# A change to a kernel

A Trainium2 kernel in raw Bass. Each change is traced through the code before it is run; then its result is given, and at the end why.

## The inputs

From the reference program:

~~~python
kernel_name = 'mk_perceiver_d2_seqx_r2_0c2e60'
~~~

The reference program's inputs, by name, type and shape:

~~~text
x: float32 [4, 128, 512]
ctx_1024: float32 [4, 2048, 512]
L0_xattn_Wq: float32 [512, 512]
L0_xattn_bq: float32 [512]
L0_xattn_Wk: float32 [512, 512]
L0_xattn_bk: float32 [512]
L0_xattn_Wv: float32 [512, 512]
L0_xattn_bv: float32 [512]
L0_xattn_Wo: float32 [512, 512]
L0_xattn_bo: float32 [512]
L0_attn_W_in: float32 [2320, 512]
L0_attn_conv_w: float32 [1280, 4]
L0_attn_conv_b: float32 [1280]
L0_attn_dt_bias: float32 [16]
L0_attn_A_log: float32 [16]
L0_attn_D_param: float32 [16]
L0_attn_norm_w: float32 [1024]
L0_attn_W_out: float32 [512, 1024]
L0_ffn_gate_w: float32 [8, 512]
L0_ffn_gate_b: float32 [8]
L0_ffn_expert_bias: float32 [8]
L0_ffn_w1: float32 [8, 512, 2048]
L0_ffn_b1: float32 [8, 2048]
L0_ffn_w2: float32 [8, 2048, 512]
L0_ffn_b2: float32 [8, 512]
L1_xattn_w_q: float32 [512, 512]
L1_xattn_b_q: float32 [512]
L1_xattn_w_kv: float32 [512, 1024]
L1_xattn_b_kv: float32 [1024]
L1_xattn_w_out: float32 [512, 512]
L1_xattn_b_out: float32 [512]
L1_attn_Wq: float32 [512, 512]
L1_attn_bq: float32 [512]
L1_attn_Wk: float32 [512, 512]
L1_attn_bk: float32 [512]
L1_attn_Wv: float32 [512, 512]
L1_attn_bv: float32 [512]
L1_attn_Wo: float32 [512, 512]
L1_attn_bo: float32 [512]
L1_ffn_gate_w: float32 [8, 512]
L1_ffn_w_gate: float32 [8, 256, 512]
L1_ffn_w_up: float32 [8, 256, 512]
L1_ffn_w_down: float32 [8, 512, 256]
~~~

## The kernel

This version passes the check below. Parts that the changes do not touch are left out, as marked.

~~~python
from contextlib import ExitStack
import math
import concourse.bass as bass
from concourse import mybir
F32 = mybir.dt.float32
ALU = mybir.AluOpType
ACT = mybir.ActivationFunctionType
AX = mybir.AxisListType
P = 128
B = 4
T = B * P
D = 512
KD = D // P
# ... lines 14 to 17 left out
H = 16
DK = D // H
G = H // 4
# ... lines 21 to 25 left out
E = 8
# ... lines 27 to 29 left out
MORE = (T - 1) // P
TILES = E + MORE
# ... lines 32 to 51 left out
class Tiles:
    def __init__(self, sems, plan, banks=8):
        self.ready, self.read = sems[0], {"act": sems[1], "dve": sems[2]}
        self.banks = banks
        self.number, self.reader, self.count = {}, {}, {}
# ... lines 57 to 65 left out
    def wait_free(self, pe, key):
        n = self.number[key] - self.banks
        if n >= 0:
            old = self.keys[n]
            pe.wait_ge(self.read[self.reader[old]], self.count[old])
    def wait_ready(self, eng, key):
        eng.wait_ge(self.ready, self.number[key] + 1)
    def wait_read(self, eng, key):
        eng.wait_ge(self.read[self.reader[key]], self.count[key])
    def signal(self, key):
        return self.read[self.reader[key]]
def build(nc, a, out):
    ctx = ExitStack()
    with ctx:
        def sb(name, shape):
            return ctx.enter_context(nc.sbuf_tensor(name, shape, F32))
        def sem(name):
            return ctx.enter_context(nc.semaphore(name))
        F32R = mybir.dt.float32r
        def overlay(name, at, shape, dt=F32):
            size = 4 * math.prod(shape[1:])
            assert at + size <= OVERLAY, name
            return nc.alloc_sbuf_tensor_at(name, shape, dt, offset=overlay_at + at)
        X = sb("X", [P, B, D])
        xn = sb("xn", [P, B, D])
# ... lines 91 to 93 left out
        ident = sb("ident", [P, P])
# ... lines 95 to 99 left out
        topv = sb("topv", [P, 4, B])
# ... lines 101 to 112 left out
        KB = 1024
# ... lines 114 to 138 left out
        count = overlay("count", 178 * KB, [P, P])
        ones = overlay("ones", 178 * KB + 512, [P, P])
        own = overlay("own", 179 * KB, [P, 8])
        route = overlay("route", 180 * KB, [P, 8, 2 * E])
        rank = overlay("rank", 181 * KB, [P, 2, B, E])
        slot = overlay("slot", 182 * KB, [P, B])
        expert = overlay("expert", 182 * KB + 64, [P, 4])
        expert_int = overlay("expert_int", 182 * KB + 96, [P, 4], mybir.dt.int32)
        def part(at, *shape, dt_p=P):
            n = math.prod(shape)
            assert at * 512 + n <= ARENA, (at, shape)
            v = arena[0:dt_p, at * 512:at * 512 + n]
            if len(shape) == 2:
                v = v.rearrange("p (a b) -> p a b", a=shape[0])
            if len(shape) == 3:
                v = v.rearrange("p (a b c) -> p a b c", a=shape[0], b=shape[1])
            return v
        w_zdt = part(0, KD, DI + H)
        w_xbc = part(9, KD, CB * P)
        w_out = part(19, DI // P, D)
        wo0 = part(27, KD, D)
        pre = part(27, CB, B * (P + TAPS - 1))
        conv = part(38, CB, T)
        zsil = part(48, B, DI)
        sig = part(56, 4, D)
        dtx = part(0, B, DI)
        xD = part(9, B, DI)
        seg = part(27, 4, 4 * P)
        decay = part(31, 4, 4 * P)
        GT = part(35, B, P)
        gated = part(48, B, DI)
        gT = part(38, DI // P, T)
        xtok = part(60, B, DI)
        sqj = part(36, DI)
        NW = 4
        w1q = [overlay(f"w1q{n}", 4 * n * (KD * FQ + 8), [P, KD * FQ + 4])[:] for n in range(NW)]
        w2q = [part(at, 4, D) for at in (27, 31, 56, 60)]
        hT = [part(36 + n, 4, P) for n in range(2)]
        xg = part(38, KD, P)
        pick = part(39, B, P)
        put = overlay("put", 40 * 2 * KB, [P, T], F32R)
        y_hi = overlay("y_hi", 41 * 2 * KB, [P, D], F32R)
# ... lines 181 to 186 stand in the diff
        wqB, wkB, wvB, woB = (part(4 * n, KD, D) for n in range(4))
        qT = part(25, G, T)
        kT = part(29, G, T)
        vt = part(33, B, D)
        pr = [part(at, 4, 4 * P) for at in (56, 41)]
        prT = part(60, 4, 4 * P)
        causal_r = overlay("causal_r", 47 * 2 * KB, [P, 4 * P], F32R)
        ident_r = overlay("ident_r", 179 * KB + 512, [P, P], F32R)
        wg = [part(at, KD, I1) for at in (17, 48)]
        wu = [part(at, KD, I1) for at in (19, 50)]
        wd = [part(at, IB, D) for at in (21, 52)]
        sgF = part(25, IB, P)
        huF = part(26, IB, P)
        ps = ctx.enter_context(nc.psum_tensor("ps", [P, 8, 512], F32))
# ... lines 201 to 209 left out
        dve_step = sem("dve_step")
# ... lines 211 to 220 left out
        w_split = sem("w_split")
# ... lines 222 to 260 left out
        w2_loaded = [sem(f"w2_loaded{n}") for n in range(NW)]
        b2_loaded = sem("b2_loaded")
# ... lines 263 to 268 stand in the diff
        gathered = [sem("gathered0"), sem("gathered1")]
        xg_ready = [sem("xg_ready0"), sem("xg_ready1")]
# ... lines 271 to 274 left out
        y_written = [sem("y_written0"), sem("y_written1")]
        combined = [sem("combined0"), sem("combined1")]
# ... lines 277 to 292 left out
        down_done = sem("down_done")
# ... lines 294 to 314 left out
        tiles2 = Tiles(s2, plan2)
# ... lines 316 to 331 left out
        tiles3 = Tiles(s3, plan3)
# ... lines 333 to 344 left out
        def kv_bank(tile):
            return tile % 8 if isinstance(tile, int) and tile < PROLOGUE else 7
        block = ctx.enter_context(nc.Block())
        @block.sync
        def _(sp):
            def wait_in_loop(semaphore, value):
                sp.wait_ge(semaphore, value)
                sp.sem_inc(sp_waited, 1)
            sp.dma_start(X[:], a["x"].rearrange("b p d -> p b d")).then_inc(x_loaded, 16)
            sp.dma_start(cols[:], a["cols"]).then_inc(consts_loaded, 16)
            sp.dma_start(bv0[:], a["bv0"]).then_inc(consts_loaded, 16)
            sp.dma_start(wq0[:], a["wq0"]).then_inc(w0_loaded, 16)
            sp.dma_start(w_raw[:], a["w_kv0"]).then_inc(w_loaded, 16)
            for j in range(NZB):
                sp.dma_start(ctx_raw[:, j], a["ctxT"][0, j]).then_inc(ctx_loaded[j], 16)
            def move_k(k, g, j):
                wait_in_loop(k_read, k + 1)
                for r in range(4):
                    sp.dma_start(K_rows[g % 2][j * DK:(j + 1) * DK, r], K_tile[j % 2][r * DK:(r + 1) * DK])\
                      .then_inc(k_moved[j], 16)
            for j in range(NZB):
# ... lines 366 to 371 stand in the diff
                    if 8 <= i < 8 + NZB:
                        j = i - 8
                        wait_in_loop(kv_tile, b * 2 * H + (PROLOGUE + tiles_before(i) + 1))
                        sp.dma_start(ctx_raw[:, j], a["ctxT"][bass.ds(b + 1, 1), j].rearrange("o p k z -> (o p) k z"))\
# ... lines 376 to 378 left out
            sp.wait_ge(kv_tile, PROLOGUE + 2 * H * B - 12)
            for j in range(NZB):
                sp.wait_ge(k_moved[j], 64 * B * G)
            sp.dma_start(wo0, a["wo0"]).then_inc(wo0_loaded, 16)
            for dst, src in ((w_xbc, "w_xbc"), (w_zdt, "w_zdt"), (w_out, "w_out")):
                sp.dma_start(dst, a[src]).then_inc(wB_loaded, 16)
            sp.wait_ge(o_written, B * G + 2)
            sp.dma_start(rows[:], a["rows"]).then_inc(rows_loaded, 16)
            def quarter_loads(e, q):
                sp.dma_start(w1q[q], a["w1"][bass.ds(e, 1), q].rearrange("o p f -> (o p) f"))\
                  .then_inc(w1_loaded[q], 16)
                sp.dma_start(w2q[q], a["w2"][bass.ds(e, 1), q].rearrange("o p k f -> (o p) k f"))\
                  .then_inc(w2_loaded[q], 16)
            sp.wait_ge(gated_ready, B)
            for q in range(4):
                quarter_loads(0, q)
            sp.wait_ge(tiles2.read["dve"], tiles2.count[("mo", B - 1)])
# ... lines 396 to 411 stand in the diff
            sp.wait_ge(tiles3.ready, tiles3.number[("o3", B - 1)] + 1)
            def small_loads(n, e):
# ... lines 414 to 433 stand in the diff
                pool.affine_select(out=m, in_=m, compare_op=keep, fill=fill, base=0, pattern=pattern,
                                   channel_multiplier=channel).then_inc(made, 1)
            near_diagonal(ident[:], 0.0, ALU.not_equal, 1.0, [[-1, P]], 1, consts_made, 1)
# ... lines 437 to 443 left out
            for r in range(1, 4):
                first = ident[:, 0:DK] if r == 1 else fold[:]
                pool.tensor_tensor(fold[:], first, ident[:, r * DK:(r + 1) * DK], ALU.add).then_inc(fold_made, 1)
                pool.wait_ge(fold_made, r)
            def queries(n, batch, g, splits):
                if not (isinstance(n, int) and n < 2):
                    pool.wait_ge(scores_ready, n * 8 - 8)
                pool.wait_ge(ctx_split, splits)
                for r in range(4):
                    d = slice(r * DK, (r + 1) * DK)
                    own = xn[d, batch, g * P:(g + 1) * P] if isinstance(batch, int) else \
                        xn[d, bass.ds(batch, 1), g * P:(g + 1) * P].rearrange("p o t -> p (o t)")
                    for j in range(NZB):
                        ins = pool.tensor_copy(q_rows[g % 2][j * DK:(j + 1) * DK, r], own)
                    ins.then_inc(q_copied, 1)
                    pool.wait_ge(q_copied, n * 4 + (r + 1))
                pool.sem_inc(q_ready, 1)
# ... lines 461 to 467 left out
                split_context(n, n)
            for m in range(G):
# ... lines 470 to 475 stand in the diff
                for half in range(2):
                    for n in range(half * NZB, (half + 1) * NZB):
# ... lines 478 to 486 left out
            pool.iota(count[:], [[1, P]], base=0, channel_multiplier=0, allow_small_or_imprecise_dtypes=True)\
                .then_inc(masks_made, 1)
            pool.iota(own[:], [[0, 8]], base=0, channel_multiplier=1, allow_small_or_imprecise_dtypes=True)\
# ... lines 490 to 494 left out
            for b in range(B):
                tiles2.wait_read(pool, ("xt", b, 1))
                pool.tensor_tensor(xD[:, b], xtok[:, b], row("d_param"), ALU.mult).then_inc(xD_ready, 1)
            tiles2.wait_ready(pool, ("gt", B - 1))
# ... lines 499 to 504 stand in the diff
                    b, r = n // 4, n % 4
                    pool.wait_ge(sm_factor, base + n + 1)
# ... lines 507 to 512 stand in the diff
            def step(ins):
                steps[0] += 1
                ins.then_inc(act_step, 1)
                act.wait_ge(act_step, steps[0])
# ... lines 517 to 533 left out
            def k_tile(n, tile, g, j):
# ... lines 535 to 537 left out
                elif not (isinstance(n, int) and n == 0):
# ... lines 539 to 632 left out
            act.sem_inc(sq_ready, 1)
# ... lines 634 to 645 left out
            def tile_tokens(l, t):
                act.wait_ge(gathered[l], t + 1)
# ... lines 648 to 658 left out
            act.wait_ge(combined[0], TILES + 1)
# ... lines 660 to 713 left out
            act.activation(topv[:, 1], topv[:, 0], ACT.Sigmoid).then_inc(choice_ready, 1)
# ... lines 715 to 725 left out
            act.wait_ge(combined[1], TILES + 1)
# ... lines 727 to 729 left out
        def _(dve):
            steps = [0]
            def step(ins):
                steps[0] += 1
                ins.then_inc(dve_step, 1)
                dve.wait_ge(dve_step, steps[0])
            def last_step(ins):
                steps[0] += 1
                ins.then_inc(dve_step, 1)
# ... lines 739 to 744 left out
            def layernorm(n, with_stats=True):
# ... lines 746 to 754 left out
                dve.tensor_scalar(small[:, 0], mv[:, :, 1], EPS, None, ALU.add).then_inc(var_ready[n], 1)
                dve.wait_ge(std_ready[n], 1)
                rsqrt(small[:, 0], small[:, 1], small[:, 2])
                for b in range(B):
                    dve.tensor_scalar(xn[:, b], X[:, b], mv[:, b, 0:1], small[:, 1, b:b + 1],
                                      ALU.subtract, ALU.mult).then_inc(xn_ready[n], 1)
# ... lines 761 to 777 left out
            for n in range(2):
                dve.wait_ge(w_hi_made, n + 1)
                dve.tensor_tensor(w_lo[:, n], w_raw[:, n], w_hi[:, n].bitcast(F32), ALU.subtract).then_inc(w_split, 1)
            dve.wait_ge(consts_loaded, 32)
            def context_sum(batch, n):
# ... lines 783 to 786 left out
                dve.tensor_reduce(dst, ctx_raw[:, j, k], AX.X, ALU.add).then_inc(ctx_summed, 1)
            for n in range(2 * NZB):
                context_sum(0, n)
            for m in range(G):
                tiles1.wait_ready(dve, ("q0", m))
                dve.tensor_scalar(xn[:, :, m * P:(m + 1) * P],
                                  ps[:, tiles1.bank(("q0", m))].rearrange("p (b t) -> p b t", b=B), col("bq0", m), QSCALE,
                                  ALU.add, ALU.mult).then_inc(tiles1.read["dve"], 1)
            tiles1.wait_read(dve, ("q0", G - 1))
            def v_tile(tile, v, pair):
                dve.wait_ge(kv_tile, tile + 1)
                dve.tensor_tensor(V[pair][:, 2 * v:2 * v + 2], ps[:, kv_bank(tile)].rearrange("p (c d) -> p c d", c=2),
                                  bv0[:, pair * 2 * P:(pair + 1) * 2 * P].unsqueeze(1).to_broadcast([P, 2, 2 * P]),
                                  ALU.add).then_inc(v_read, 1)
            def maxima(s, i):
                for c in range(2):
                    dve.wait_ge(scores_ready, 2 * s + c + 1)
                    ins = dve.tensor_reduce(negmax[:, i % 2, 1 + c:2 + c], ps[:, 2 * c:2 * c + 2], AX.XY, ALU.max)
                ins.then_inc(max_part, 1)
                dve.wait_ge(max_part, s + 1)
                dve.tensor_scalar(negmax[:, i % 2, 0:1], negmax[:, i % 2, 1:2], negmax[:, i % 2, 2:3], -1.0,
                                  ALU.max, ALU.mult).then_inc(max_ready, 1)
# ... lines 809 to 812 left out
            def row_factors(n, g):
                def own(ins, k):
                    ins.then_inc(norm_step, 1)
                    dve.wait_ge(norm_step, n * 3 + k)
                own(dve.tensor_tensor(osum[:, 0], rsum[:, g % 2, :, 0], rsum[:, g % 2, :, 1], ALU.add), 1)
                own(dve.tensor_scalar(osum[:, 1], osum[:, 0], 1e-10, None, ALU.add), 2)
                own(dve.reciprocal(osum[:, 2], osum[:, 1]), 3)
            def group_output(n, g, batch):
                dve.wait_ge(folded, n * 4 + 4)
                dst = xn[:, batch, g * P:(g + 1) * P] if isinstance(batch, int) else \
                    xn[:, bass.ds(batch, 1), g * P:(g + 1) * P].rearrange("p o t -> p (o t)")
                dve.tensor_tensor(dst.rearrange("p (h d) -> p h d", h=4),
                                  ps[:, 6, g % 2 * P:(g % 2 + 1) * P].rearrange("p (h d) -> p h d", h=4),
# ... lines 826 to 835 stand in the diff
                    context_sum(b + 1, 2 * (i - 10) + 1)
                if before:
# ... lines 838 to 850 left out
            with dve.Fori(0, B - 1) as b:
                for i in range(2, H + 2):
                    head(b * H + i, i, b * 2 * H + (PROLOGUE + tiles_before(i)), b)
            for i in range(2, H + 2):
                head((B - 1) * H + i, i, (B - 1) * 2 * H + PROLOGUE + tiles_before(i), B - 1, before=i <= H,
                     scores=i < H, project=i < H - G, values=i < 8, more_context=False)
# ... lines 857 to 861 left out
            def silu(m):
                dve.wait_ge(conv_sig, m + 1)
                dve.tensor_tensor(conv[:, m], conv[:, m], sig[:, m % 4], ALU.mult).then_inc(conv_ready, 1)
            for m in range(CB):
                cm = conv[:, m].rearrange("p (b t) -> p b t", b=B)
                tiles2.wait_read(dve, ("xbc", m))
                step(dve.tensor_scalar(cm, preb[:, m, :, 0:P], col("conv_w", m * TAPS), col("conv_b", m),
                                       ALU.mult, ALU.add))
# ... lines 870 to 878 left out
            for b in range(B):
                tiles2.wait_ready(dve, ("dt", b))
                dve.tensor_tensor(dts[:, 0, b * H:(b + 1) * H], ps[:, tiles2.bank(("dt", b)), 0:H],
                                  row("dt_bias"), ALU.add).then_inc(tiles2.read["dve"], 1)
# ... lines 883 to 886 left out
            dve.tensor_scalar(dts[:, 3], dts[:, 2], 1.0, None, ALU.add).then_inc(dt_in, 1)
# ... lines 888 to 901 left out
            for n, (b, f) in enumerate([(b, f) for b in range(B) for f in range(2)]):
                dve.wait_ge(z_sig, n + 1)
                dve.tensor_tensor(zsil[:, b, f * 512:(f + 1) * 512], ps[:, tiles2.bank(("z", b, f))],
                                  sig[:, n % 4], ALU.mult).then_inc(tiles2.read["dve"], 1)
            def segments(n):
# ... lines 907 to 910 left out
                dve.tensor_tensor(seg[:, n % 4].rearrange("p (h j) -> p h j", h=4),
                                  later[:].unsqueeze(1).to_broadcast([P, 4, P]),
                                  dts[:, 9, o:o + 4].unsqueeze(2).to_broadcast([P, 4, P]),
                                  ALU.mult).then_inc(seg_ready, 1)
# ... lines 915 to 920 left out
            def dt_x(b):
                tiles2.wait_read(dve, ("xt", b, 1))
                dve.tensor_tensor(dtx[:, b].rearrange("p (h d) -> p h d", h=H),
                                  xtok[:, b].rearrange("p (h d) -> p h d", h=H),
                                  dts[:, 8, b * H:(b + 1) * H].unsqueeze(2).to_broadcast([P, H, HD]),
                                  ALU.mult).then_inc(dtx_ready, 1)
# ... lines 927 to 934 left out
            for b in range(B):
# ... lines 936 to 948 left out
                dve.tensor_tensor(gated[:, b], xD[:, b], zsil[:, b], ALU.mult).then_inc(gated_ready, 1)
            dve.wait_ge(sq_ready, 1)
            dve.tensor_scalar(small[:, 5], small[:, 4], 1.0 / DI, EPS, ALU.mult, ALU.add).then_inc(dt_in, 1)
            dve.wait_ge(sq_ready, 2)
            rsqrt(small[:, 5], small[:, 6], small[:, 7])
            for b in range(B):
                dve.scalar_tensor_tensor(gated[:, b], gated[:, b], small[:, 6, b:b + 1], row("norm_w"),
                                         ALU.mult, ALU.mult).then_inc(gated_ready, 1)
            add_output(tiles2, "mo")
            layernorm(2, with_stats=False)
            def gating(tiles, st, bias):
                for b in range(B):
                    tiles.wait_ready(dve, (st, b))
                    o = slice(b * E, (b + 1) * E)
                    src = ps[:, tiles.bank((st, b)), 0:E]
                    if bias:
                        ins = dve.tensor_tensor(gat[:, 0, o], src, row("gate_b"), ALU.add)
                    else:
                        ins = dve.tensor_copy(gat[:, 0, o], src)
                    ins.then_inc(tiles.read["dve"], 1)
                tiles.wait_read(dve, (st, B - 1))
                if bias:
                    for b in range(B):
                        o = slice(b * E, (b + 1) * E)
                        ins = dve.tensor_tensor(gat[:, 0, o], gat[:, 0, o], row("expert_b"), ALU.add)
# ... lines 974 to 976 left out
                step(dve.tensor_reduce(topv[:, 0], view(0), AX.X, ALU.max))
                step(dve.tensor_tensor(view(2), view(0), topv[:, 0].unsqueeze(2).to_broadcast([P, B, E]),
                                       ALU.is_equal))
                step(dve.tensor_tensor(view(3), view(2), ramp8[:].unsqueeze(1).to_broadcast([P, B, E]), ALU.mult))
                step(dve.tensor_reduce(topv[:, 2], view(3), AX.X, ALU.max))
                step(dve.tensor_tensor(view(1), view(3), topv[:, 2].unsqueeze(2).to_broadcast([P, B, E]),
                                       ALU.is_equal))
# ... lines 984 to 989 stand in the diff
                def by_batch(v):
                    return v.unsqueeze(1).to_broadcast([P, B, E])
# ... lines 992 to 994 left out
                step(dve.tensor_scalar(extra, tokens, float(P), None, ALU.is_gt))
                for m in range(2, MORE + 1):
                    step(dve.scalar_tensor_tensor(extra, tokens, float(m * P), extra, ALU.is_gt, ALU.add))
                step(dve.tensor_copy(route[:, 2, E:2 * E], extra))
                for at, d in ((2, 1), (3, 2), (2, 4)):
                    step(dve.tensor_tensor(route[:, 5 - at, E:2 * E], route[:, at, E:2 * E],
                                           route[:, at, E - d:2 * E - d], ALU.add))
                upto = route[:, 3, E:2 * E]
                v = route[:, 5:5 + MORE, 0:E]
                step(dve.tensor_tensor(v, upto.unsqueeze(1).to_broadcast([P, MORE, E]),
                                       count[:, 0:MORE].unsqueeze(2).to_broadcast([P, MORE, E]), ALU.is_le))
                step(dve.tensor_reduce(expert[:, 0:MORE], v, AX.X, ALU.add))
# ... lines 1007 to 1009 left out
                step(dve.scalar_tensor_tensor(jump, jump, -1.0, ramp8[:], ALU.add, ALU.add))
                step(dve.tensor_scalar(rank[:, 0], R, float(P), None, ALU.is_gt))
                step(dve.tensor_tensor(rank[:, 0], rank[:, 0], by_batch(jump), ALU.mult))
                step(dve.tensor_tensor(rank[:, 0], rank[:, 0], by_batch(ramp8[:]), ALU.subtract))
                dve.scalar_tensor_tensor(rank[:, 1], rank[:, 0], float(P), R, ALU.mult, ALU.add)\
                   .then_inc(tiles.read["dve"], 1)
                tiles.wait_read(dve, "rank")
# ... lines 1017 to 1029 stand in the diff
            def first_tile(tiles, l):
                pick_tile(l)
                tiles.wait_ready(dve, "slot_row")
# ... lines 1033 to 1060 stand in the diff
                layernorm(norm, with_stats=(st == "3"))
                for m in range(G):
                    tiles3.wait_ready(dve, ("q" + st, m))
                    dve.tensor_scalar(qT[:, m], ps[:, tiles3.bank(("q" + st, m))], col(qbias, m),
                                      1.0 if st == "3" else QSCALE, ALU.add, ALU.mult)\
# ... lines 1066 to 1068 left out
                for b in range(B):
                    tiles3.wait_ready(dve, ("v" + st, b))
                    dve.tensor_tensor(vt[:, b], ps[:, tiles3.bank(("v" + st, b))], row(vbias), ALU.add)\
                       .then_inc(tiles3.read["dve"], 1)
                def score_max(b, r):
# ... lines 1074 to 1078 left out
                    dve.tensor_scalar(row_max[:, 1, n % 4], row_max[:, 0, n % 4], -1.0, None, ALU.mult)\
                       .then_inc(sm_max, 1)
                def score_sum(b, r):
                    tiles3.wait_read(dve, ("s" + st, b, r))
                    o = slice(r * 4, (r + 1) * 4)
                    step(dve.tensor_reduce(sums[:, b % 2, 0, o], S4(pr[b % 2][:, r])[:, :, 0 if st == "3" else 1:],
                                           AX.X, ALU.add))
                    if st == "3":
                        dve.reciprocal(scale[:, b % 2, o], sums[:, b % 2, 0, o]).then_inc(sm_factor, 1)
                def factors(b):
                    some, t, u = (sums[:, b % 2, i] for i in range(3))
                    first = pr[b % 2].rearrange("p r (g z) -> p (r g) z", g=G)[:, :, 0]
                    step(dve.tensor_tensor(t, some, first, ALU.add))
                    step(dve.reciprocal(t, t))
                    step(dve.tensor_tensor(u, some, t, ALU.mult))
                    step(dve.tensor_scalar(u, u, 1e-9, None, ALU.max))
                    step(dve.reciprocal(u, u))
                    step(dve.tensor_scalar(t, t, SM, None, ALU.mult))
                    step(dve.scalar_tensor_tensor(scale[:, b % 2], u, 1.0, t, ALU.add, ALU.mult))
                    dve.tensor_tensor(first, first, t, ALU.mult).then_inc(sm_factor, 4)
# ... lines 1099 to 1112 left out
            dve.sem_inc(choice_ready, 1)
            dve.wait_ge(choice_ready, 2)
# ... lines 1115 to 1121 stand in the diff
                   .then_inc(hu_step, 1)
                dve.wait_ge(hu_step, t + 1)
# ... lines 1124 to 1131 stand in the diff
                    small_expert(i * 2 + n)
            small_expert(TILES - 1)
            for b in range(1, B, 2):
                dve.tensor_copy(X[:, b], ps[:, 4 + b]).then_inc(out_copied[1], 1)
        @block.tensor
        def _(pe):
            def turn(tiles, st, src, wait):
                for b in range(B):
                    wait(b)
                    tiles.wait_free(pe, (st, "turn", b))
                    for k in range(KD):
                        ins = pe.transpose(ps[:, tiles.bank((st, "turn", b)), k * P:(k + 1) * P],
                                           src[:, b, k * P:(k + 1) * P], ident[:])
# ... lines 1145 to 1151 left out
            def by_token(tiles, key, xT, b, w, lo, hi, chunks=KD):
                tiles.wait_free(pe, key)
                for k in range(chunks):
                    ins = pe.matmul(ps[:, tiles.bank(key), 0:hi - lo], xT[:, k, b * P:(b + 1) * P], w[:, k, lo:hi],
                                    start=(k == 0), stop=(k == chunks - 1))
                ins.then_inc(tiles.ready, 1)
            pe.sem_inc(probs_ready, 2)
            pe.sem_inc(turned, 4)
            pe.sem_inc(probsT_read["act"], 1)
            pe.sem_inc(probsT_read["dve"], 1)
# ... lines 1162 to 1170 stand in the diff
            turn(tiles1, "n0", xn, lambda b: pe.wait_ge(xn_ready[0], b + 1))
            tiles1.wait_read(pe, ("n0", "turn", B - 1))
# ... lines 1173 to 1180 left out
            def wait_v(count):
                if not (isinstance(count, int) and count == 0):
                    pe.wait_ge(v_read, count)
# ... lines 1184 to 1268 left out
            pe.wait_ge(w_split, 2)
# ... lines 1270 to 1295 left out
            turn(tiles2, "a0", xn, lambda b: pe.wait_ge(o_written, B * G + 2))
# ... lines 1297 to 1300 left out
            turn(tiles2, "n1", xn, lambda b: pe.wait_ge(xn_ready[1], b + 1))
# ... lines 1302 to 1343 left out
            for b in range(B):
                pe.wait_ge(gated_ready, B + b + 1)
                for f in range(2):
                    key = ("gturn", b, f)
                    tiles2.wait_free(pe, key)
                    for c in range(4):
                        ins = pe.transpose(ps[:, tiles2.bank(key), c * P:(c + 1) * P],
                                           gated[:, b, (4 * f + c) * P:(4 * f + c + 1) * P], ident[:])
                    ins.then_inc(tiles2.ready, 1)
            for b in range(B):
                tiles2.wait_read(pe, ("gturn", b, 1))
                by_token(tiles2, ("mo", b), gT, b, w_out, 0, D, chunks=DI // P)
            turn(tiles2, "n2", xn, lambda b: pe.wait_ge(xn_ready[2], b + 1))
# ... lines 1357 to 1371 left out
            for b in range(B):
                ins = pe.transpose(ps[0:E, tiles2.bank("oneT"), b * P:(b + 1) * P], onehot[:, b], ident[:])
            ins.then_inc(tiles2.ready, 1)
            def slot_product(tiles, l):
                pe.wait_ge(diag_ready[l], 1)
                tiles.wait_free(pe, "slot_row")
# ... lines 1378 to 1393 stand in the diff
                        ins = pe.matmul(ps[:, 4 + b], put[:, b * P:(b + 1) * P], y[:], start=False, stop=False,
                                        skip_group_check=True)
                ins.then_inc(combined[l], 1)
# ... lines 1397 to 1404 left out
            def project(t, q):
                pe.wait_ge(w2_loaded[q], t * 16 + 16)
                pe.wait_ge(h_written, t * 4 + q + 5)
                if q == 0:
                    pe.wait_ge(y_written[0], t + 1)
                for m in range(4):
                    ins = pe.matmul(ps[:, 2], hT[q % 2][:, m], w2q[q][:, m],
                                    start=(q == 0 and m == 0), stop=(q == 3 and m == 3))
# ... lines 1413 to 1419 stand in the diff
                pe.matmul(ps[:, 4 + b], onehotT[:, b * P:(b + 1) * P], b2, start=False, stop=True)
            with pe.Fori(0, TILES) as t:
                pe.wait_ge(xg_ready[0], t + 1)
                hidden(t, 0)
# ... lines 1424 to 1432 stand in the diff
                tiles3.wait_read(pe, ("n" + st, "turn", B - 1))
                pe.wait_ge(*((wD_loaded, 5 * 16) if st == "3" else (wE_loaded, 4 * 16)))
# ... lines 1435 to 1438 left out
                for b in range(B):
                    by_token(tiles3, ("v" + st, b), kvT, b, wv, 0, D)
# ... lines 1441 to 1450 left out
                def scores(b):
# ... lines 1452 to 1484 left out
                def output(b):
# ... lines 1486 to 1488 left out
                    by_token(tiles3, ("o" + st, b), xnT, b, wo, 0, D)
                if st == "3":
                    pe.wait_ge(mask_rounded, 2)
                scores(0)
                scores(1)
                for b in range(B):
                    turns(b)
                    values(b)
                    if b + 2 < B:
                        scores(b + 2)
# ... lines 1499 to 1503 left out
            turn(tiles3, "n5", xn, lambda b: pe.wait_ge(xn_ready[5], b + 1))
            tiles3.wait_read(pe, ("n5", "turn", B - 1))
            g1 = cols[:, COL["gate1"][0]:COL["gate1"][1]].rearrange("p (k e) -> p k e", k=KD)
            for b in range(B):
# ... lines 1508 to 1514 stand in the diff
                pe.wait_ge(wF_loaded[n], i * 48 + 48)
                pe.wait_ge(xg_ready[1], t + 1)
                pe.wait_ge(hu_ready, t + 1)
                for bank, w in ((0, wg[n]), (1, wu[n])):
                    for m in range(IB):
                        for k in range(KD):
# ... lines 1521 to 1538 stand in the diff
    i, o = w.shape
    return w.reshape(i // 128, 128, o).transpose(1, 0, 2)
def kernel(**inputs):
# ... lines 1542 to 1550 left out
    arrays = {
# ... lines 1552 to 1555 left out
        "w_kv0": np.stack([_chunks(v[n].T) for n in ("L0_xattn_Wk", "L0_xattn_Wv")], axis=1),
        "bv0": np.broadcast_to(v["L0_xattn_bv"], (P, D)),
        "wo0": _chunks(v["L0_xattn_Wo"].T),
        "w_xbc": _chunks(w_in[:, d_xbc:d_dt]),
        "w_zdt": _chunks(np.concatenate([w_in[:, :DI], w_in[:, d_dt:]], axis=1)),
        "w_out": _chunks(v["L0_attn_W_out"].T),
        "w1": np.concatenate([v["L0_ffn_w1"].reshape(E, KD, P, 4, FQ).transpose(0, 3, 2, 1, 4).reshape(E, 4, P, KD * FQ),
                              v["L0_ffn_b1"].reshape(E, 4, 4, P).transpose(0, 1, 3, 2)], axis=3),
        "w2": v["L0_ffn_w2"].reshape(E, 4, 4, P, D).transpose(0, 1, 3, 2, 4),
        "b2": v["L0_ffn_b2"],
        "wqA": _chunks(v["L1_xattn_w_q"]), "wkA": _chunks(kvw[:, :D]), "wvA": _chunks(kvw[:, D:]),
# ... lines 1567 to 1592 left out
~~~

## The check

Each version is built for the chip and then run in the instruction-level simulator with its race detector on. The run must end, and the outputs must be finite and agree with the reference within bounds. A version can fail by a data race, a semaphore race, a deadlock, NaN or inf, wrong values, a read of memory that it has not written, or a refusal by the build. The simulator fills memory that was never written with NaN and refuses most reads of bytes that still belong to an earlier tile.

## Change 1, to the kernel above

~~~diff
--- before.py
+++ after.py
@@ -181,6 +181,10 @@
         y_lo = overlay("y_lo", 46 * 2 * KB, [P, D], F32R)
         slot_row = part(42, T)
         slot_diag = part(43, B, P)
+        rows_in = part(43, D)
+        zeros = overlay("zeros", 84 * KB, [P, D])
+        slot_int = overlay("slot_int", 182 * KB + 128, [P, B], mybir.dt.int32)
+        tokens_at = [nc.dram_tensor(f"tokens_at{n}", ((TILES + 1) * P, D), F32, kind="Internal").ap() for n in range(2)]
         b2 = part(44, D, dt_p=E)
         onehotT = part(45, T, dt_p=E)
         wqA, wkA, wvA, woA, ctx_head = (part(at, KD, D) for at in (17, 21, 48, 52, 64))
@@ -263,6 +267,11 @@
         onehot_ready = [sem("onehot_ready0"), sem("onehot_ready1")]
         experts_known = [sem("experts_known0"), sem("experts_known1")]
         diag_ready = [sem("diag_ready0"), sem("diag_ready1")]
+        zeros_made = sem("zeros_made")
+        zeros_stored = sem("zeros_stored")
+        slot_known = [sem("slot_known0"), sem("slot_known1")]
+        scattered = [sem("scattered0"), sem("scattered1")]
+        rows_in_loaded = [sem("rows_in_loaded0"), sem("rows_in_loaded1")]
         pick_ready = [sem("pick_ready0"), sem("pick_ready1")]
         put_ready = [sem("put_ready0"), sem("put_ready1")]
         tile_step = [sem("tile_step0"), sem("tile_step1")]
@@ -366,6 +375,10 @@
                 move_k(j, 0, j)
             for i in range(2):
                 move_k(NZB + i, 1, i)
+            sp.wait_ge(zeros_made, 1)
+            for to in tokens_at:
+                for t in range(TILES + 1):
+                    sp.dma_start(to[t * P:(t + 1) * P], zeros[:]).then_inc(zeros_stored, 16)
             with sp.Fori(0, B - 1) as b:
                 for i in range(2, H + 2):
                     move_k(b * H + (NZB + i), (i // 4 + 1) % G, i % 4)
@@ -396,16 +409,25 @@
             sp.dma_start(b2, a["b2"]).then_inc(b2_loaded, 16)
             for dst, src in ((ctx_head, "ctx_head"), (wqA, "wqA"), (wkA, "wkA"), (wvA, "wvA"), (woA, "woA")):
                 sp.dma_start(dst, a[src]).then_inc(wD_loaded, 16)
+            def token_rows(l, t):
+                wait_in_loop(gathered[l], t)
+                src = tokens_at[l].rearrange("(t p) d -> t p d", p=P)
+                src = src[t] if isinstance(t, int) else src[bass.ds(t, 1)].rearrange("o p d -> (o p) d")
+                sp.dma_start(rows_in, src).then_inc(rows_in_loaded[l], 16)
             def tile_loads(t, e):
+                token_rows(0, t)
                 for q in range(4):
                     wait_in_loop(h_written, t * 4 + q + 1)
                     wait_in_loop(quarter_done, t * 4 + q + 1)
                     quarter_loads(e, q)
+            sp.wait_ge(scattered[0], 16 * B)
+            tiles2.wait_read(sp, "slot_row")
             with sp.Fori(1, E) as t:
                 tile_loads(t, t)
             sp.wait_ge(experts_known[0], 1)
             with sp.Fori(E, TILES) as t:
                 tile_loads(t, sp.value_load(expert_int[0:1, bass.ds(t - E, 1)], min_val=0, max_val=E - 1))
+            token_rows(0, TILES)
             sp.wait_ge(h_written, 4 * TILES + 4)
             for dst, src in ((wqB, "wqB"), (wkB, "wkB"), (wvB, "wvB"), (woB, "woB")):
                 sp.dma_start(dst, a[src]).then_inc(wE_loaded, 16)
@@ -414,20 +436,35 @@
                 for dst, src in ((wg[n], "wg"), (wu[n], "wu"), (wd[n], "wd")):
                     sp.dma_start(dst, a[src][bass.ds(e, 1)].rearrange("o p k f -> (o p) k f"))\
                       .then_inc(wF_loaded[n], 16)
-            with sp.Fori(0, E // 2) as i:
+            for n in range(2):
+                sp.wait_ge(down_done, n + 1)
+                small_loads(n, n)
+            sp.wait_ge(scattered[1], 16 * B)
+            tiles3.wait_read(sp, "slot_row")
+            token_rows(1, 1)
+            with sp.Fori(1, E // 2) as i:
                 for n in range(2):
+                    token_rows(1, i * 2 + n)
                     wait_in_loop(down_done, i * 2 + n + 1)
                     small_loads(n, i * 2 + n)
             sp.wait_ge(experts_known[1], 1)
             for t in range(E, TILES):
+                token_rows(1, t)
                 sp.wait_ge(down_done, t + 1)
                 small_loads(t % 2, sp.value_load(expert_int[0:1, t - E:t - E + 1], min_val=0, max_val=E - 1))
+            token_rows(1, TILES)
             for b in range(B):
                 sp.wait_ge(out_copied[b % 2], b // 2 + 1)
                 sp.dma_start(out[b], X[:, b]).then_inc(stored, 16)
             sp.wait_ge(stored, B * 16)
         @block.gpsimd
         def _(pool):
+            def scatter_tokens(l):
+                pool.wait_ge(zeros_stored, 2 * (TILES + 1) * 16)
+                pool.wait_ge(slot_known[l], 1)
+                for b in range(B):
+                    pool.indirect_dma_start(tokens_at[l], bass.IndirectOffsetOnAxis(ap=slot_int[:, b:b + 1], axis=0),
+                                            xn[:, b], None).then_inc(scattered[l], 16)
             def near_diagonal(m, start, keep, fill, pattern, channel, made, count):
                 pool.memset(m, start).then_inc(made, 1)
                 pool.wait_ge(made, count)
@@ -470,6 +507,9 @@
                 tiles1.wait_read(pool, ("q0", m))
             queries(0, 0, 0, 2 * NZB)
             queries(1, 0, 1, 2 * NZB)
+            pool.wait_ge(w_split, 2)
+            pool.memset(zeros[:], 0.0).then_inc(zeros_made, 1)
+            pool.wait_ge(zeros_made, 1)
             with pool.Fori(0, B - 1) as b:
                 queries(b * G + 2, b, 2, b * 2 * NZB + 2 * NZB)
                 queries(b * G + 3, b, 3, b * 2 * NZB + 2 * NZB)
@@ -499,6 +539,7 @@
             pool.wait_ge(masks_made, 9)
             pool.tensor_copy(causal_r[:], causal[:].rearrange("p r z -> p (r z)")).then_inc(mask_rounded, 1)
             pool.tensor_copy(ident_r[:], ident[:]).then_inc(mask_rounded, 1)
+            scatter_tokens(0)
             for st in ("3", "4"):
                 base, first = (0, 0) if st == "3" else (4 * B, 1)
                 for n in range(4 * B):
@@ -507,6 +548,7 @@
                     v = pr[b % 2][:, r].rearrange("p (g z) -> p g z", g=G)[:, :, first:]
                     pool.tensor_tensor(v, v, scale[:, b % 2, r * 4:(r + 1) * 4].unsqueeze(2).to_broadcast([P, G, P - first]),
                                        ALU.mult).then_inc(sm_scaled, 1)
+            scatter_tokens(1)
         @block.scalar
         def _(act):
             steps = [0]
@@ -826,10 +868,10 @@
                                   osum[:, 2].unsqueeze(2).to_broadcast([P, 4, DK]), ALU.mult).then_inc(o_written, 1)
             def head(s, i, tile, b=None, before=True, partial=True, scores=True, project=True, values=True,
                      more_context=True):
+                if scores:
+                    maxima(s, i)
                 if partial and i % 4 == 1:
                     group_output(b * G + (i // 4 - 1), i // 4 - 1, b)
-                if scores:
-                    maxima(s, i)
                 if before:
                     probs_read(s - 1, 1)
                 if more_context and 10 <= i <= 13:
@@ -984,6 +1026,10 @@
             gating(tiles2, "gate0", True)
             def route_tokens(tiles, l):
                 dve.tensor_copy(onehot[:].rearrange("p b e -> p (b e)"), gat[:, 1]).then_inc(onehot_ready[l], 1)
+                if l:
+                    for b in range(B):
+                        ins = dve.tensor_scalar(xn[:, b], xn[:, b], topv[:, 1, b:b + 1], None, ALU.mult)
+                    last_step(ins)
                 bank = tiles.bank("rank")
                 R = ps[:, bank, 0:B * E].rearrange("p (b e) -> p b e", b=B)
                 tokens, extra, jump = route[:, 0, 0:E], route[:, 1, 0:E], route[:, 4, 0:E]
@@ -1017,13 +1063,14 @@
                 step(dve.tensor_tensor(rank[:, 0], rank[:, 1], onehot[:], ALU.mult))
                 step(dve.tensor_reduce(slot[:], rank[:, 0], AX.X, ALU.add))
                 step(dve.tensor_scalar(slot[:], slot[:], E * P - 1.0, None, ALU.add))
+                dve.wait_ge(dve_step, steps[0])
+                dve.tensor_copy(slot_int[:], slot[:]).then_inc(slot_known[l], 1)
                 dve.tensor_tensor(slot_diag, ident[:].unsqueeze(1).to_broadcast([P, B, P]),
                                   slot[:].unsqueeze(2).to_broadcast([P, B, P]), ALU.mult).then_inc(diag_ready[l], 1)
             route_tokens(tiles2, 0)
             def pick_tile(l):
                 for b in range(B):
-                    ins = dve.tensor_scalar(pick[:, b], count[:], slot[:, b:b + 1], topv[:, 1, b:b + 1] if l else None,
-                                            ALU.is_equal, *((ALU.mult,) if l else ()))
+                    ins = dve.tensor_scalar(pick[:, b], count[:], slot[:, b:b + 1], None, ALU.is_equal)
                 ins.then_inc(pick_ready[l], 1)
             def put_tile(l):
                 dve.tensor_scalar(put[:], slot_row, own[:, 0:1], None, ALU.is_equal).then_inc(put_ready[l], 1)
@@ -1033,28 +1080,25 @@
                 dve.tensor_copy(slot_row, ps[:, tiles.bank("slot_row")]).then_inc(tiles.read["dve"], 1)
                 tiles.wait_read(dve, "slot_row")
                 put_tile(l)
-            def next_pick(l, t):
-                dve.wait_ge(gathered[l], t + 1)
-                dve.wait_ge(pick_ready[l], t + 1)
-                dve.tensor_scalar(slot[:], slot[:], -float(P), None, ALU.add).then_inc(tile_step[l], 1)
-                dve.wait_ge(tile_step[l], t * 2 + 1)
-                pick_tile(l)
+            def next_put(l, t):
+                dve.wait_ge(combined[l], t + 1)
+                dve.tensor_scalar(own[:, 0:1], own[:, 0:1], float(P), None, ALU.add).then_inc(tile_step[l], 1)
+                dve.wait_ge(tile_step[l], t + 1)
+                put_tile(l)
             def tile_output(l, t):
-                dve.wait_ge(combined[l], t + 1)
                 dve.tensor_copy(y_hi[:], ps[:, 2]).then_inc(y_rounded[l], 1)
                 dve.wait_ge(y_rounded[l], t + 1)
                 dve.tensor_tensor(y_lo[:], ps[:, 2], y_hi[:].bitcast(F32), ALU.subtract).then_inc(y_written[l], 1)
-                dve.wait_ge(combined[l], t + 2)
-                dve.wait_ge(put_ready[l], t + 1)
-                dve.tensor_scalar(own[:, 0:1], own[:, 0:1], float(P), None, ALU.add).then_inc(tile_step[l], 1)
-                dve.wait_ge(tile_step[l], t * 2 + 2)
-                put_tile(l)
+            step(dve.tensor_scalar(own[:, 0:1], own[:, 0:1], -float(P), None, ALU.add))
+            for y in (y_hi, y_lo):
+                ins = dve.tensor_scalar(y[:], xn[:, 0], 0.0, None, ALU.mult)
+            ins.then_inc(y_written[0], 1)
             first_tile(tiles2, 0)
             step(dve.tensor_reduce(csum[:].rearrange("p k b -> p b k"),
                                    csum_blk[:].rearrange("p (b n) k -> p b k n", b=B), AX.X, ALU.add))
             dve.sem_inc(csum_ready, 1)
             with dve.Fori(0, TILES) as t:
-                next_pick(0, t)
+                next_put(0, t)
                 dve.wait_ge(quarter_done, t * 4 + 8)
                 tile_output(0, t)
             def small_attention(st, norm, qbias, vbias, obias):
@@ -1115,7 +1159,6 @@
             step(dve.tensor_scalar(own[:, 0:1], own[:, 0:1], -float(TILES * P), None, ALU.add))
             route_tokens(tiles3, 1)
             def small_expert(t):
-                next_pick(1, t)
                 dve.wait_ge(g_sig, t + 1)
                 dve.wait_ge(down_done, t + 2)
                 dve.tensor_tensor(huF, ps[:, 0, 0:IB * P].rearrange("p (m s) -> p m s", m=IB), sgF, ALU.mult)\
@@ -1124,8 +1167,10 @@
                 dve.wait_ge(gu_tile, t * 2 + 2)
                 dve.tensor_tensor(huF, huF, ps[:, 1, 0:IB * P].rearrange("p (m s) -> p m s", m=IB), ALU.mult)\
                    .then_inc(hu_ready, 1)
+                next_put(1, t)
                 dve.wait_ge(down_done, t + 3)
                 tile_output(1, t)
+            dve.sem_inc(y_written[1], 1)
             first_tile(tiles3, 1)
             with dve.Fori(0, TILES // 2) as i:
                 for n in range(2):
@@ -1162,9 +1207,6 @@
             pe.sem_inc(o_written, 2)
             pe.sem_inc(quarter_done, NW)
             pe.sem_inc(h_written, 4)
-            for l in range(2):
-                pe.sem_inc(y_written[l], 1)
-                pe.sem_inc(combined[l], 1)
             pe.sem_inc(down_done, 2)
             pe.sem_inc(hu_ready, 1)
             pe.wait_ge(consts_made, 8)
@@ -1378,16 +1420,20 @@
                 pe.matmul(ps[:, tiles.bank("slot_row")], ones[:], slot_diag.rearrange("p b t -> p (b t)"),
                           start=True, stop=True).then_inc(tiles.ready, 1)
                 tiles.wait_read(pe, "slot_row")
-            def gather(l, t, chunks=range(KD)):
-                pe.wait_ge(pick_ready[l], t + 1)
-                for k in chunks:
+            def gather(l):
+                pe.wait_ge(pick_ready[l], 1)
+                for k in range(KD):
                     for b in range(B):
                         ins = pe.matmul(ps[:, 3, k * P:(k + 1) * P], xn[:, b, k * P:(k + 1) * P], pick[:, b],
                                         start=(b == 0), stop=(b == B - 1))
-                if k == KD - 1:
-                    ins.then_inc(gathered[l], 1)
+                ins.then_inc(gathered[l], 1)
+            def turn_tokens(l, t):
+                pe.wait_ge(rows_in_loaded[l], t * 16)
+                for k in range(KD):
+                    ins = pe.transpose(ps[:, 3, k * P:(k + 1) * P], rows_in[:, k * P:(k + 1) * P], ident[:])
+                ins.then_inc(gathered[l], 1)
             def combine(l, t):
-                pe.wait_ge(y_written[l], t + 2)
+                pe.wait_ge(y_written[l], t + 1)
                 pe.wait_ge(put_ready[l], t + 1)
                 for b in range(B):
                     for y in (y_hi, y_lo):
@@ -1413,7 +1459,7 @@
                 ins.then_inc(quarter_done, 1)
             tiles2.wait_read(pe, "oneT")
             slot_product(tiles2, 0)
-            gather(0, 0)
+            gather(0)
             pe.wait_ge(b2_loaded, 16)
             for b in range(B):
                 pe.matmul(ps[:, 4 + b], ident[:], X[:, b], start=True, stop=False)
@@ -1424,9 +1470,12 @@
                 for q in range(4):
                     if q < 3:
                         hidden(t, q + 1)
+                    else:
+                        turn_tokens(0, t + 1)
+                    if q == 0:
+                        combine(0, t)
                     project(t, q)
-                gather(0, t + 1)
-                combine(0, t)
+            combine(0, TILES)
             pe.wait_ge(xg_ready[0], TILES + 1)
             def small_attention(st, norm, wq, wk, wv, wo, kvT):
                 turn(tiles3, "n" + st, xn, lambda b: pe.wait_ge(xn_ready[norm], b + 1))
@@ -1508,7 +1557,7 @@
                 by_token(tiles3, ("gate1", b), xnT, b, g1, 0, E)
             rank_products(tiles3, 1)
             slot_product(tiles3, 1)
-            gather(1, 0)
+            gather(1)
             for b in range(B):
                 pe.matmul(ps[:, 4 + b], ident[:], X[:, b], start=True, stop=True)
             def small_expert(t, i, n):
@@ -1521,18 +1570,17 @@
                             ins = pe.matmul(ps[:, bank, m * P:(m + 1) * P], w[:, k, m * P:(m + 1) * P], xg[:, k],
                                             start=(k == 0), stop=(k == KD - 1))
                     ins.then_inc(gu_tile, 1)
-                gather(1, t + 1, range(2))
-                pe.wait_ge(y_written[1], t + 1)
+                turn_tokens(1, t + 1)
+                combine(1, t)
                 pe.wait_ge(hu_ready, t + 2)
                 for m in range(IB):
                     ins = pe.matmul(ps[:, 2], huF[:, m], wd[n][:, m], start=(m == 0), stop=(m == IB - 1))
                 ins.then_inc(down_done, 1)
-                gather(1, t + 1, range(2, KD))
-                combine(1, t)
             with pe.Fori(0, TILES // 2) as i:
                 for n in range(2):
                     small_expert(i * 2 + n, i, n)
             small_expert(TILES - 1, TILES // 2, 0)
+            combine(1, TILES)
 def _cols(v):
     return v.reshape(-1, 128).T
 def _chunks(w):
~~~

### Trace

1. Hunks in order.
- Allocation: `rows_in = part(43, D)` (86-88 KiB, the bytes of `slot_diag`), `zeros` at 84 KiB (2 KiB, the bytes of part 42), `slot_int` at 182 KiB + 128 (16 bytes), two DRAM tensors of (TILES+1)*128 rows.
- Semaphores: `zeros_made`, `zeros_stored`, `slot_known`, `scattered`, `rows_in_loaded`.
- sync: 24 stores of `zeros` before the batch loop; `token_rows` in both expert loops; first two small loads peeled.
- gpsimd: memset of `zeros`; `scatter_tokens(0)` and `(1)`.
- vector: `maxima` before `group_output`; `xn` scaled by `topv[:,1]` for l=1; `slot_int` copy; `next_put` replaces `next_pick`; `own` starts 128 lower; `y_hi`, `y_lo` zeroed.
- tensor: seed increments removed; one gather per layer; `turn_tokens` into bank 3; `combine` lags one tile.

2. Sizes. MORE = 511//128 = 3, TILES = 11. The DRAM tensors have 12*128 rows. Stores: 2*12 = 24, adding 384 to `zeros_stored`; `scatter_tokens` waits `2 * (TILES + 1) * 16` = 384. `expert_int` ends at +112, `slot_int` takes +128 to +144. The value of OVERLAY is left out, so that assert cannot be formed.

3. Do the counts for `rows_in` meet? Layer 0: `token_rows(0,1)` waits gathered >= 1, given by `gather(0)`. Tile 0 at q=3 runs `turn_tokens(0,1)`, waiting 16. Middle, t=5: the load waits gathered >= 5, which is turn 4, run in tile 3; turn 5 waits 80. Last: `token_rows(0, TILES)` waits 11, turn 10, run in tile 9; turn 11 waits 176 and loads 1..11 give 176. Rows 1408..1535 exist and are zeros. No load overtakes a turn, since each load waits for the previous turn.

4. Layer 1: loads are t=1, then i=1..3 give 2..7, then 8, 9, 10, 11. `small_loads` for n=0,1 wait `down_done` 1 and 2, covered by the seed of 2. `small_loads(0,2)` waits 3, met after expert 0, which needs turn 1 only. No cycle appears.

5. Bank 3 and `xg`. `hidden(t,0)` follows `xg_ready` >= t+1, so ScalarE has read bank 3 before turn t+1 writes it. Does the earlier `gathered` increment let ScalarE overwrite `xg` too soon? `hidden(t,3)` is issued at q=2 and the turn at q=3; the Trainium skill (TensorE page) says matmuls complete in program order. In layer 1 both gate and up products precede the turn. Closed by that order.

6. `y_written` and `combined`. Layer 0: the zeroing gives y_written 1, so `combine(0,0)` passes and gives combined 1. `next_put(0,0)` waits 1, steps `own` to p, writes `put`. `project(0,0)` waits y_written >= 1; `tile_output(0,0)` makes it 2. `combine(0,1)` waits y_written 2 and put_ready 2. Last: `combine(0,11)` waits 12 and 12; combined becomes 12, and ScalarE waits `TILES + 1` = 12. `y_hi` is overwritten only after combined t+1.

7. `own` begins at p-128, never equal to a slot, so the first `put` is all zero. After 11 steps it is p+1280; subtracting 1408 returns p-128 for layer 1. `tile_step` rises once per tile and its wait is t+1.

8. In layer 1 `combine(1,0)` reads `y_hi` after small attention. Part 41 belongs to `pr[1]` there, so the bytes are written probabilities, finite, times a zero `put`. `y_lo` at 92 KiB keeps the last tile's remainder. Values add zero. The `dve.sem_inc(y_written[1], 1)` stands late in DVE's stream. Small attention has finished by then.

9. Layer 1 cannot deadlock through bank 2: DVE does hu_ready, then `next_put(1,t)` needing combined t+1, while `combine(1,t)` needs only y_written t+1, from the preceding output (at t=0 from the seed), and put_ready t+1, from the preceding put. `down` then overwrites bank 2 after that output was read.

10. Scatter. `xn` and `slot_int` are written before `slot_known`. The indices are unique positions of tokens, so the skill's duplicate-index warning is not met. The indirect DMA is issued from GpSimd, as that page asks. sync waits `scattered[l]` >= 64 before reading rows. `slot_int` for l=1 is rewritten after layer 0 combined, a chain through those loads. Scaling `xn` replaces the factor formerly in `pick`; the transposes of `xn` finished before gating.

11. `rows_in` lies on `slot_diag`: sync waits for `slot_row` to be read, which follows the product. Later `pr[1]` covers 86 KiB only after turn 11. Closed.

12. `head`: `maxima` needs `scores_ready`, `group_output` needs `folded`. The PE order between them is left out, so nothing can be closed there; no printed score wait depends on this group's `o_written`.

13. `zeros` at 84 KiB: who owns those bytes before and after? Before, the memset follows `w_split` >= 2, fitting a raw weight buffer whose placement is left out. sync then issues 24 stores that read `zeros`. What comes later on the same bytes? `put` at `40 * 2 * KB` beside `part(39)` and `y_hi` at 41 shows arena part n at 2n KiB. `conv = part(38, CB, T)`: each m takes 512 floats, one part, so `conv[:, 4]` is part 42, 84-86 KiB, exactly `zeros`.

14. Which wait separates the stores' reads from DVE's `step(dve.tensor_scalar(cm, ...))` at m=4? `zeros_stored` is new and is waited on in one place, `scatter_tokens`. Its first call stands after the xD work and the mask copies. `conv` is written well before that. sync itself waits `k_moved` for other DMAs, then issues `wo0` and the w loads; their semaphores count their own data.

15. Could the shared queue give the order? The skill's DMA page says completion is not FIFO per issuing engine; ordering comes from the completion semaphore. A strongly ordered increment covers earlier writes of its SDMA engine, and the page does guarantee earlier reads on one queue of one engine. But the k engines used vary with shape, while a wait on the store's semaphore would record the order. In simulated time the stores end long before, yet no wait on `zeros_stored` ties them to `conv[:, 4]`.

16. Weighing. Counts, values and loops hold. The fault met first is the DVE write of `conv[:, 4]` at 84 KiB against the unawaited DMA reads of `zeros`. It is a missing edge on every schedule, if the detector does not credit queue order to DMAs. Remaining uncertainty lies there and in the omitted placements. The forecast is a data race.

Verdict before the run: it fails with a data race (chance of passing: 40 in 100).

### Result

The version read memory that it had not written, or went out of bounds.

~~~text
RuntimeError: Attempt to read data for sbuf tensor y_hi_87 (id: 69) accessed memory that's potentially conflicting with
  - arena_67 (line 88, 
~~~

## Trying a fix

The message (cut after `arena_67 (line 88, `) says a read through `y_hi_87` met bytes that belong to `arena_67`. `y_hi` sits at part 41. Layer 0 zeroes it first, but small attention then writes `pr[1] = part(41, 4, 4 * P)` through the arena. Layer 1 supplies only `dve.sem_inc(y_written[1], 1)`, so `combine(1, 0)`, new in the change, reads `y_hi` before any `tile_output(1, 0)`. Step 8 saw these bytes and called them harmless. A repair can write `y_hi` and `y_lo` before that count; DVE already writes neighbouring parts there. The lag slips at its other end too: `tile_output` no longer waits `combined[1]` to `TILES + 1`, so DVE's last copies of `ps[:, 4 + b]` may precede `combine(1, TILES)`. They need that wait.

~~~diff
--- before.py
+++ after.py
@@ -1171,5 +1171,7 @@
                 dve.wait_ge(down_done, t + 3)
                 tile_output(1, t)
-            dve.sem_inc(y_written[1], 1)
+            for y in (y_hi, y_lo):
+                ins = dve.tensor_scalar(y[:], xn[:, 0], 0.0, None, ALU.mult)
+            ins.then_inc(y_written[1], 1)
             first_tile(tiles3, 1)
             with dve.Fori(0, TILES // 2) as i:
@@ -1177,4 +1179,5 @@
                     small_expert(i * 2 + n)
             small_expert(TILES - 1)
+            dve.wait_ge(combined[1], TILES + 1)
             for b in range(1, B, 2):
                 dve.tensor_copy(X[:, b], ps[:, 4 + b]).then_inc(out_copied[1], 1)
~~~

The zeroing repeats layer 0's form from finite `xn`, after `slot_row` and `slot_diag` have already reused attention's bytes, and raises `y_written[1]` by the same 1. `combined[1]` reaches 12 through tiles 0 to 11, none of which needs DVE's final copies, so the new wait ends. No space is added. The risk is a fault hidden behind this one, such as the unawaited reads of `zeros` or a left-out line; that weighs less than the two closed places. Chance of passing: 77 in 100.

The patched version passed the check.

The run confirms that both hunks together pass; it tested neither alone, and nothing was run on a chip. The zeroing cures the fault and keeps the lag; the wait restores needed order. Zeroing inside `first_tile` should serve both layers.

Three wordings need correcting. "new in the change": `combine(1, 0)` existed, but ran after expert 0's output. "after `slot_row`": that copy follows the zeroing. "tiles 0 to 11": tiles end at 10, combines at 11.

## Why change 1 failed

The deciding rule comes from the stated check: most reads are refused while their bytes still belong to another tensor. For this matmul operand a factor of zero in `put` did not excuse it. A semaphore count gives order but writes nothing. Before the change the seed of 1 met a wait for `t + 2`, so every combine followed a `tile_output` that had written `y_hi` and `y_lo` under their own names.

On a chip this read alone would likely do no harm: `own` starts at p-128, so `put` is all zero, and the probabilities are finite (not run).

The added `dve.wait_ge(combined[1], TILES + 1)` closes a separate fault. DVE had waited only for combined 11, yet copied `ps[:, 4 + b]` for b = 1 and 3 while `combine(1, TILES)` could still be writing those banks. The Trainium skill (PSUM page) calls simultaneous access to one bank and quadrant by two engines a collision, and an early copy would also lack the last tile's rows. That would harm a chip (not run).

The trace in hindsight. Step 8 went wrong. It saw that "Part 41 belongs to `pr[1]` there" and closed with "Values add zero". It tested only the arithmetic, not whether the read is allowed.

Step 6 followed the last combine to ScalarE's `TILES + 1` wait but not to DVE's own copies of `ps[:, 4 + b]`. The removed `dve.wait_ge(combined[l], t + 2)` had given 12 at t=10; `next_put` gives only 11. So step 16's "Counts, values and loops hold" is false.

The fault named in steps 13 to 16, `zeros` against `conv[:, 4]`, has the same lines in the patched version, which passed with the race detector on. The forecast of a data race on that pair is therefore refuted for this checker; step 16 had made it depend on the detector not crediting queue order. Within one ring a later packet's write does come after an earlier packet's read, so the weight loads that sync issues after the stores may carry the order. The printed lines do not show which rings each DMA uses, and the pass does not settle the chip.

To carry over. When a lagged loop's first trip is seeded by a bare semaphore increment, check in every layer who last wrote the operand's bytes and under which tensor name, even if it is multiplied by zero; and recount every engine's final wait after a removed one.
